# A change to a kernel

A Trainium2 kernel in raw Bass. Each change is traced through the code before it is run; then its result is given, and at the end why.

## The inputs

From the reference program:

~~~python
kernel_name = 'mk_metaformer_d4_conv_nchw384_r4_38385e'
~~~

The reference program's inputs, by name, type and shape:

~~~text
x: float32 [16, 96, 16, 16]
L0_conv_w_large: float32 [96, 1, 13, 13]
L0_conv_w_small: float32 [96, 1, 3, 3]
L0_conv_g_l: float32 [96]
L0_conv_b_l: float32 [96]
L0_conv_m_l: float32 [96]
L0_conv_v_l: float32 [96]
L0_conv_g_s: float32 [96]
L0_conv_b_s: float32 [96]
L0_conv_m_s: float32 [96]
L0_conv_v_s: float32 [96]
L0_conv_g_i: float32 [96]
L0_conv_b_i: float32 [96]
L0_conv_m_i: float32 [96]
L0_conv_v_i: float32 [96]
L0_ffn_gate_w: float32 [96, 4]
L0_ffn_gate_b: float32 [4]
L0_ffn_w1: float32 [4, 96, 384]
L0_ffn_b1: float32 [4, 384]
L0_ffn_w2: float32 [4, 384, 96]
L0_ffn_b2: float32 [4, 96]
L1_conv_Wq: float32 [96, 24]
L1_conv_q_scale: float32 [96]
L1_conv_q_bias: float32 [96]
L1_conv_Wk: float32 [96, 96]
L1_conv_k_scale: float32 [96]
L1_conv_k_bias: float32 [96]
L1_conv_Wv: float32 [192, 96]
L1_conv_v_scale: float32 [192]
L1_conv_v_bias: float32 [192]
L1_conv_Wp: float32 [24, 192]
L1_conv_p_scale: float32 [24]
L1_conv_p_bias: float32 [24]
L1_conv_Wo: float32 [96, 24]
L1_conv_o_scale: float32 [96]
L1_conv_o_bias: float32 [96]
L1_ffn_gate_w: float32 [96, 4]
L1_ffn_gate_b: float32 [4]
L1_ffn_w1: float32 [4, 96, 384]
L1_ffn_b1: float32 [4, 384]
L1_ffn_w2: float32 [4, 384, 96]
L1_ffn_b2: float32 [4, 96]
L2_conv_w_v: float32 [96, 1, 3, 3]
L2_conv_b_v: float32 [96]
L2_conv_w_q: float32 [96, 1, 3, 3]
L2_conv_b_q: float32 [96]
L2_conv_w_k: float32 [96, 1, 3, 3]
L2_conv_b_k: float32 [96]
L2_conv_w_off1: float32 [96, 1, 3, 3]
L2_conv_b_off1: float32 [96]
L2_conv_ln_g: float32 [96]
L2_conv_ln_b: float32 [96]
L2_conv_w_off2: float32 [2, 96]
L2_conv_w_out: float32 [96, 96]
L2_ffn_gate_w: float32 [96, 4]
L2_ffn_gate_b: float32 [4]
L2_ffn_w1: float32 [4, 96, 384]
L2_ffn_b1: float32 [4, 384]
L2_ffn_w2: float32 [4, 384, 96]
L2_ffn_b2: float32 [4, 96]
L3_conv_wq_dw: float32 [96, 1, 3, 3]
L3_conv_wq_bn_g: float32 [96]
L3_conv_wq_bn_b: float32 [96]
L3_conv_wq_bn_m: float32 [96]
L3_conv_wq_bn_v: float32 [96]
L3_conv_wq_pw: float32 [128, 96]
L3_conv_wkv_dw: float32 [96, 1, 3, 3]
L3_conv_wkv_bn_g: float32 [96]
L3_conv_wkv_bn_b: float32 [96]
L3_conv_wkv_bn_m: float32 [96]
L3_conv_wkv_bn_v: float32 [96]
L3_conv_wkv_pw: float32 [256, 96]
L3_conv_wo: float32 [96, 128]
L3_conv_bo: float32 [96]
L3_ffn_W1: float32 [384, 96]
L3_ffn_b1: float32 [384]
L3_ffn_W2: float32 [96, 384]
L3_ffn_b2: float32 [96]
~~~

## The kernel

This version passes the check below. Parts that the changes do not touch are left out, as marked.

~~~python
from contextlib import ExitStack
import numpy as np
import concourse.bass as bass
from concourse import mybir
F32 = mybir.dt.float32
F32R = mybir.dt.float32r
ALU = mybir.AluOpType
ACT = mybir.ActivationFunctionType
AX = mybir.AxisListType
P = 128
C = 96
CB = C + 1
NI = 16
SIDE = 16
PIX = SIDE * SIDE
NT = NI * PIX // P
HALF = C // 2
KL, KS = 13, 3
GC = P // SIDE
NG = C // GC
NE, HID = 4, 4 * C
KC = HID // P
GT = 4
GW = GT * P
HEADS, KD, DH = 6, 16, 32
# ... lines 26 to 30 left out
def wait(eng, sem, count):
    if isinstance(count, int) and count <= 0:
        return
    eng.wait_ge(sem, count)
class Chain:
    def __init__(self, eng, sem, start=0):
        self.eng, self.sem, self.start, self.n = eng, sem, start, 0
    def sync(self, ins):
        ins.then_inc(self.sem, 1)
        self.n += 1
        self.eng.wait_ge(self.sem, self.start + self.n)
# ... lines 42 to 44 left out
def layernorm_stats(dve, chain, tiles, stats, mean, var, eps, rows=P):
    n = len(tiles)
    for j, tile in enumerate(tiles):
        last = dve.bn_stats(stats[0:rows, j, :], tile)
# ... lines 49 to 56 left out
def layernorm_apply(dve, chain, tiles, outs, stats, mean, rstd, rows=P):
# ... lines 58 to 62 left out
        last = dve.tensor_scalar(out, tile, mean[0:rows, j:j + 1], rstd[0:rows, j:j + 1],
                                 ALU.subtract, ALU.mult)
    return last
class Scope:
    def __init__(self, nc, ctx, tag):
        self.nc, self.ctx, self.tag = nc, ctx, tag
    def sb(self, name, shape, dtype=F32):
        return self.ctx.enter_context(self.nc.sbuf_tensor(f"{self.tag}_{name}", shape, dtype))
    def psum(self, name, shape):
        return self.ctx.enter_context(self.nc.psum_tensor(f"{self.tag}_{name}", shape, F32))
    def sem(self, name):
        return self.nc.alloc_semaphore(name=f"{self.tag}_{name}")
# ... lines 75 to 89 left out
class WeightWork:
    def __init__(self, s, T, bank):
        self.T, self.bank = T, bank
        self.w1, self.w2 = T["l3_w1"], T["l3_w2"]
        self.w2f = self.w2[:, :, :].rearrange("p k c -> p (k c)")
# ... lines 95 to 97 left out
        self.sg = s.sb("sg", [P, 2, HID])
# ... lines 99 to 103 left out
        T, rs, mu = self.T, self.rs, self.mu
# ... lines 105 to 123 left out
    def dve_centre(self, dve, chain):
        w1, w2, mu = self.w1, self.w2, self.mu
# ... lines 126 to 131 left out
        for k in range(KC):
            part = self.w2_groups(k)
            dve.tensor_tensor(part, part, mu[:, 1, :].unsqueeze(2).broadcast_to([P, QG, R2]), ALU.subtract)
        dve.memset(w1[0:C, QG * R1:HID], 0.0)
        chain.sync(dve.memset(w2[:, :, QG * R2:C], 0.0))
        dve.sem_inc(self.centred, 1)
    def act_signs(self, act):
# ... lines 139 to 160 stand in the diff
        eye = s.sb("eye", [P, SIDE])
        eyes = s.sb("eyes", [P, NG, SIDE])
        own = s.sb("own", [P, GC])
        mhalf = s.sb("mhalf", [P, 3 * NG])
        stats = s.sb("stats", [P, NT, 6])
        mean = s.sb("mean", [P, NT])
        var = s.sb("var", [P, NT])
        rstd = s.sb("rstd", [P, NT])
        conv = s.sb("conv", [P, 2, PIX])
        back = x0[:, :, :].rearrange("p (h x) c -> p h x c", h=2)
# ... lines 171 to 176 stand in the diff
            ("mhalf_set", "v_eps", "bn_pow", "ln_var", "ln_rstd"))
        dve_step, band_done, full_done, xn_done = (s.sem(n) for n in
# ... lines 179 to 187 stand in the diff
                half = slice(h * SIDE, (h + 1) * SIDE)
                sp.dma_start(x0[:, half, :], A["x_rows"][:, half, :]).then_inc(x0_in[h], 16)
            sp.dma_start(T["ident"][:, :], A["ident"]).then_inc(ident_in, 16)
            sp.wait_ge(w_in, 64)
            load_weights(sp, T, A)
        @block.gpsimd
        def _(pool):
# ... lines 195 to 206 stand in the diff
            act.dma_start(band[:, :, :, :], A["band"]).then_inc(w_in, 16)
# ... lines 208 to 237 stand in the diff
            dve.wait_ge(bn_in, 16)
            chain.sync(dve.tensor_scalar(shift[:, :, :], bn[:, 3, :, :], BN_EPS, None, ALU.add))
            dve.sem_inc(v_eps, 1)
            tiles = [x0[:, t, :] for t in range(NT)]
            halves = [slice(h * SIDE, (h + 1) * SIDE) for h in range(2)]
            for h, half in enumerate(halves):
# ... lines 244 to 292 stand in the diff
                    g, h = 2 * g2 + k // 2, k % 2
# ... lines 294 to 327 stand in the diff
    chain.sync(dve.tensor_reduce(smax[:, :], scores, AX.X, ALU.max))
    chain.sync(dve.tensor_tensor(logit[:, :, :], scores, wide(smax[:, :]), ALU.subtract))
    dve.sem_inc(logit_done, 1)
    dve.sem_inc(gates_read, 1)
    for e in range(NE):
        dve.memset(rank[:, :, e], float(NE - 1 - e))
def choose_experts(dve, chain, F, p, exp_done, count):
    wide = lambda a: a.unsqueeze(2).broadcast_to([P, GT, NE])
    smax, prob, ge, rank, best = F.smax, F.prob, F.ge, F.rank, F.gate[:, p, :, :]
    wait(dve, exp_done, count)
# ... lines 338 to 341 left out
        last = dve.tensor_tensor(ge[:, d - 1, :, 0:NE - d], prob[:, :, 0:NE - d], prob[:, :, d:NE], ALU.is_ge)
# ... lines 343 to 345 left out
        last = dve.tensor_tensor(rank[:, :, d:NE], rank[:, :, d:NE], ahead, ALU.add)
# ... lines 347 to 356 left out
class ExpertFront:
    def __init__(self, nc, ctx):
# ... lines 359 to 361 left out
        self.xn = s.sb("xn", [P, GT, C])
        self.xt = s.sb("xt", [CB, 2, GW])
        self.xh = s.sb("xh", [CB, 2, GW], F32R)
        self.xl = s.sb("xl", [CB, 2, GW], F32R)
        self.stats = s.sb("stats", [P, GT, 6])
        self.mean, self.var, self.rstd, self.mhalf, self.smax = (s.sb(n, [P, GT]) for n in
                                                                 ("mean", "var", "rstd", "mhalf", "smax"))
        self.euler = s.sb("euler", [P, GT * NE])
        self.logit, self.prob, self.rank = (s.sb(n, [P, GT, NE]) for n in ("logit", "prob", "rank"))
        self.ge = s.sb("ge", [P, 3, GT, NE])
        self.gate = s.sb("gate", [P, 2, GT, NE])
    def begin(self, s, T, layer, tp, gp):
# ... lines 374 to 384 stand in the diff
        pool.wait_ge(self.var_done, 1)
        pool.tensor_tensor(self.rstd[:, :], self.var[:, :], self.mhalf[:, :], ALU.pow).then_inc(self.rstd_done, 1)
    def pool_exp(self, pool):
        pool.wait_ge(self.logit_done, 1)
        pool.tensor_tensor(self.prob[:, :, :], self.euler[:, :].rearrange("p (t e) -> p t e", e=NE),
                           self.logit[:, :, :], ALU.pow).then_inc(self.exp_done, 1)
    def dve_stats(self, dve, chain):
        layernorm_stats(dve, chain, [self.T["X"][:, j, :] for j in range(GT)], self.stats, self.mean, self.var, 1e-5)
        dve.sem_inc(self.var_done, 1)
    def dve_apply(self, dve, chain):
        dve.wait_ge(self.rstd_done, 1)
        layernorm_apply(dve, chain, [self.T["X"][:, j, :] for j in range(GT)], [self.xn[:, j, :] for j in range(GT)],
                        self.stats, self.mean, self.rstd).then_inc(self.xn_done, 1)
    def dve_weights(self, dve, e):
        dve.wait_ge(self.w_high, e + 1)
        dve.tensor_tensor(self.expert(self.w1l, e), self.expert(self.w1, e), self.expert(self.w1h, e).bitcast(F32),
                          ALU.subtract).then_inc(self.w_low, 1)
    def dve_low(self, dve):
        dve.wait_ge(self.xt_done, 1)
        dve.tensor_tensor(self.xl[0:C, 0, :], self.xt[0:C, 0, :], self.xh[0:C, 0, :].bitcast(F32), ALU.subtract
                          ).then_inc(self.xl_done, 1)
    def dve_logits(self, dve, chain):
        dve.wait_ge(self.gates_in, 1)
        gate_logits(dve, chain, self, self.gp.rearrange("p (t e) -> p t e", e=NE), self.logit_done, self.gates_read)
    def dve_gates(self, dve, chain):
        choose_experts(dve, chain, self, 0, self.exp_done, 1)
    def act_weights(self, act, e):
        if e == 0:
            act.wait_ge(self.loaded, 64)
        act.activation(self.expert(self.w1h, e), self.expert(self.w1, e), ACT.Copy).then_inc(self.w_high, 1)
    def act_tokens(self, act):
        act.wait_ge(self.turned, 1)
        act.activation(self.xh[0:C, 0, :], self.tp[0:C, :], ACT.Copy)
        act.activation(self.xt[0:C, 0, :], self.tp[0:C, :], ACT.Copy).then_inc(self.xt_done, 1)
    def pe_turn(self, pe):
        pe.wait_ge(self.xn_done, 1)
        for j in range(GT):
            last = pe.transpose(self.tp[0:C, j * P:(j + 1) * P], self.xn[:, j, :], self.T["ident"][:, :])
        last.then_inc(self.turned, 1)
# ... lines 424 to 440 left out
class ThirdFront:
# ... lines 442 to 444 left out
        self.xn = s.sb("xn", [P, 2, 4, C])
        self.xp = s.sb("xp", [C, 2, 2 * PAD, PAD])
        self.stats = s.sb("stats", [P, NT, 6])
        self.diff, self.mean, self.var, self.rstd, self.mhalf = (s.sb(n, [P, NT]) for n in
                                                                 ("diff", "mean", "var", "rstd", "mhalf"))
    def begin(self, s, T, tp, bank):
        self.T, self.tp = T, tp
        self.consts, self.var_done, self.rstd_done, self.xn_done, self.turned, self.step = (
            s.sem(f"next_{n}") for n in ("consts", "var_done", "rstd_done", "xn_done", "turned", "step"))
        return self
# ... lines 455 to 466 left out
    def pool_rstd(self, pool):
        pool.wait_ge(self.var_done, 1)
        for part in (slice(0, GT), slice(GT, NT - GT)):
            pool.tensor_tensor(self.rstd[:, part], self.var[:, part], self.mhalf[:, part], ALU.pow
                               ).then_inc(self.rstd_done, 1)
# ... lines 472 to 484 left out
    def dve_weights(self, dve, chain):
        pass
    def pe_turn(self, pe):
        pe.wait_ge(self.xn_done, 1)
        for t in range(4):
            ins = pe.transpose(self.tp[0:C, t * P:(t + 1) * P], self.xn[:, 0, t, :], self.T["ident"][:, :])
        ins.then_inc(self.turned, 1)
    def pe_weights(self, pe):
        pass
    def act_tokens(self, act):
        act.wait_ge(self.consts, 2)
        act.wait_ge(self.turned, 1)
        act.activation(self.xp[:, 0, :, :].rearrange("c (i y) x -> c i y x", i=2)[:, :, 1:SIDE + 1, 1:SIDE + 1],
                       self.tp[0:C, :].rearrange("c (i y x) -> c i y x", i=2, x=SIDE), ACT.Copy)
class FourthFront:
    def __init__(self, nc, ctx):
        s = Scope(nc, ctx, "fourth")
        self.inv = s.sb("inv", [C, 2])
        self.shift = s.sb("shift", [C, 2])
        self.wqt = s.sb("wqt", [C, KS * KS, INNER])
        self.cq = s.sb("cq", [INNER, 1])
        self.xn = s.sb("xn", [P, 2, 2, C])
        self.xp = s.sb("xp", [C, 2, PAD, PAD])
        self.stats = s.sb("stats", [P, NT, 6])
        self.diff, self.mean, self.var, self.rstd, self.mhalf = (s.sb(n, [P, NT]) for n in
                                                                 ("diff", "mean", "var", "rstd", "mhalf"))
    def begin(self, s, T, tp, bank):
        self.T, self.tp, self.bank = T, tp, bank
        (self.consts, self.var_done, self.rstd_done, self.xn_done, self.turned, self.folded, self.vw_in, self.step) = (
            s.sem(f"next_{n}") for n in ("consts", "var_done", "rstd_done", "xn_done", "turned", "folded", "vw_in",
                                         "step"))
        return self
    def pool_weights(self, pool):
        taps, bn, wq = self.T["l3_taps"], self.T["l3_bn"], self.T["l3_wq"]
        inv, shift = self.inv, self.shift
        TAPS = KS * KS
        chain = Chain(pool, self.consts)
# ... lines 522 to 533 left out
    def pool_rstd(self, pool):
        pool.wait_ge(self.var_done, 1)
        for part in (slice(0, GT), slice(GT, NT - GT)):
            pool.tensor_tensor(self.rstd[:, part], self.var[:, part], self.mhalf[:, part], ALU.pow
                               ).then_inc(self.rstd_done, 1)
# ... lines 539 to 551 left out
    def dve_weights(self, dve, chain):
        dve.wait_ge(self.vw_in, 1)
        dve.tensor_copy(self.cq[:, :], self.bank[:, C:C + 1])
        dve.tensor_copy(self.T["l3_wkv"][:, 2 * INNER:2 * INNER + C], self.bank[0:C, 0:C])
    def pe_turn(self, pe):
        pe.wait_ge(self.xn_done, 1)
        for t in range(2):
            ins = pe.transpose(self.tp[0:C, t * P:(t + 1) * P], self.xn[:, 0, t, :], self.T["ident"][:, :])
        ins.then_inc(self.turned, 1)
# ... lines 561 to 565 left out
    def act_tokens(self, act):
        act.wait_ge(self.folded, 1)
        act.wait_ge(self.turned, 1)
        act.activation(self.xp[:, 0, 1:SIDE + 1, 1:SIDE + 1],
                       self.tp[0:C, 0:PIX].rearrange("c (y x) -> c y x", x=SIDE), ACT.Copy)
def moe(nc, T, A, layer, follow=None):
    w1, w2, gw, b2 = T["moe"][layer]
    X, ident, F = T["X"], T["ident"], T["front"]
    w1h, w1l, xn, xt, xh, xl, gate = F.w1h, F.w1l, F.xn, F.xt, F.xh, F.xl, F.gate
    STEPS = NT // GT
    UPS = 4
    with ExitStack() as ctx:
        s = Scope(nc, ctx, f"moe{layer}")
        hid = s.sb("hid", [P, NE * KC, GW])
        up = [s.psum(f"up{i}", [P, 512]) for i in range(UPS)]
        tp = s.psum("tp", [P, 512])
# ... lines 582 to 593 stand in the diff
        def steps(eng, step):
            step(0, 0, False)
# ... lines 596 to 599 left out
        if layer == 0:
            @block.sync
            def _(sp):
                for n in range(1, 3):
                    load_expert_weights(sp, T, A, n)
                for h in range(2):
                    half = slice(h * NT // 2, (h + 1) * NT // 2)
                    rows = T["scratch"][h * (NI // 2) * PIX:(h + 1) * (NI // 2) * PIX, :]
                    sp.wait_ge(added, NE * STEPS // 2 * (h + 1))
                    sp.dma_start(rows.rearrange("(p x) c -> p x c", x=SIDE), X[:, half, :]).then_inc(T["stored"][h], 16)
                    sp.wait_ge(T["stored"][h], 16)
                    sp.dma_start(X[:, half, :], rows.rearrange("(t p) c -> p t c", p=P)).then_inc(T["reread"][h], 16)
# ... lines 612 to 623 stand in the diff
            def rstd_of(g):
                pool.wait_ge(var_done, g)
                pool.tensor_tensor(F.rstd[:, :], F.var[:, :], F.mhalf[:, :], ALU.pow).then_inc(rstd_done, 1)
            def exp_of(g):
                pool.wait_ge(logit_done, g)
                pool.tensor_tensor(F.prob[:, :, :], F.euler[:, :].rearrange("p (t e) -> p t e", e=NE),
                                   F.logit[:, :, :], ALU.pow).then_inc(exp_done, 1)
# ... lines 631 to 633 left out
            if follow:
                pool.wait_ge(exp_done, STEPS - 1)
                follow.pool_rstd(pool)
        @block.vector
        def _(dve):
# ... lines 639 to 670 left out
            def step(g, p, last):
                chain = Chain(dve, dve_step, base + g * EACH)
                begun = follow if last else None
                ahead = Chain(dve, follow.step) if begun else None
                if begun:
# ... lines 676 to 681 stand in the diff
                if begun:
                    begun.dve_tokens(dve, ahead)
# ... lines 684 to 686 left out
                if not last:
                    low_of(g + 1, 1 - p)
                    logits_of(g + 1, chain)
                    if follow and not (isinstance(g, int) and g == 0):
                        follow.dve_group(dve, g - 1)
                    choose_experts(dve, chain, F, 1 - p, exp_done, g + 1)
                if begun:
                    begun.dve_weights(dve, ahead)
# ... lines 695 to 712 stand in the diff
            def gelus(g, e):
                for k in range(KC):
# ... lines 715 to 718 left out
                    act.activation(hid[:, n, :], up[n % UPS][:, :], ACT.Gelu).then_inc(hid_done, 1)
            def turned_out(g, p):
# ... lines 721 to 734 stand in the diff
                gelus(g, 2)
                if not last:
# ... lines 737 to 744 left out
        def _(pe):
            def turn(g):
                wait(pe, xn_done, g)
                wait(pe, xt_done, g - 1)
                for j in range(GT):
                    last = pe.transpose(tp[0:C, j * P:(j + 1) * P], xn[:, j, :], ident[:, :])
                last.then_inc(turned, 1)
# ... lines 752 to 758 left out
            def ups(g, p, e):
                if e == 0:
                    wait(pe, xl_done, g)
                for k in range(KC):
# ... lines 763 to 767 left out
                    pe.matmul(bank, w1h[:, n, :], xl[:, p, :], start=False, stop=True).then_inc(up_done, 1)
            def downs(g, e):
# ... lines 770 to 774 left out
                        last = pe.matmul(dn[e % 2][:, j * C:(j + 1) * C], hid[:, n, j * P:(j + 1) * P], w2[:, n, :],
                                         start=(k == 0), stop=(k == KC - 1))
# ... lines 777 to 784 stand in the diff
                    if e == NE - 2 and last and follow:
                        pe.wait_ge(xt_done, STEPS - 1)
# ... lines 787 to 791 left out
                    if e == NE - 2 and not last:
                        turn(g + 1)
                if not last:
                    ups(g + 1, 1 - p, 0)
# ... lines 796 to 805 stand in the diff
                stay_awake(pe, up[0], ident, 4)
                for cols in (C, 2 * C, GW):
                    for _ in range(6):
                        pe.matmul(up[0][:, 0:cols], w1h[:, 0, :], xh[:, 0, 0:cols], start=True, stop=True)
def l1_attention(nc, T, A):
    X, ident = T["X"], T["ident"]
    H, NB = HEADS, NI
# ... lines 813 to 816 left out
    with ExitStack() as ctx:
# ... lines 818 to 824 left out
        xn = s.sb("xn", [P, 2, 2, P])
        xi = s.sb("xi", [P, RX, PIX])
        xs = s.sb("xs", [P, RX2, PIX], F32R)
        xl = s.sb("xl", [P, RX2, PIX], F32R)
# ... lines 829 to 838 left out
        stats = s.sb("stats", [P, NT, 6])
        diff = s.sb("diff", [P, NT])
        mean = s.sb("mean", [P, NT])
        var = s.sb("var", [P, NT])
        rstd = s.sb("rstd", [P, NT])
        mhalf = s.sb("mhalf", [P, NT])
# ... lines 845 to 853 left out
        S = {n: s.sem(n) for n in names}
        F = T["front"].begin(s, T, 1, m1, m1[:, 0:GT * NE])
        block = ctx.enter_context(nc.Block())
        FIRST, SECOND = 8, NT // 2
# ... lines 858 to 870 left out
                pool.tensor_tensor(rstd[:, part], var[:, part], mhalf[:, part], ALU.pow).then_inc(S["rstd_done"], 1)
# ... lines 872 to 875 left out
                pool.tensor_copy(xn[:, b % 2, :, C:CT], xn[:, b % 2, :, C - DS:C]).then_inc(S["xn_done"], 1)
# ... lines 877 to 915 left out
                dve.sem_inc(S["var_done"], 1)
# ... lines 917 to 1028 left out
            def tokens_out(b):
                wait(act, S["tok_in"], b + 1)
                wait(act, S["unit_in"], 3 * (b - RX2 + 1))
                wait(act, S["y_in"], b - RX + 1)
                act.activation(xs[:, b % RX2, :], m3[:, 0:PIX], ACT.Copy)
                act.activation(xi[:, b % RX, :], m3[:, 0:PIX], ACT.Copy).then_inc(S["x_high"], 1)
# ... lines 1035 to 1246 left out
def l2_conv(nc, T, A):
    X, ident = T["X"], T["ident"]
    TAPS = KS * KS
    NP = NI // 2
# ... lines 1251 to 1253 left out
    BATCHES = ((0, NT - GT), (NT - GT, NT))
    B = T["third"]
    diag, xn, xp, stats, diff, mean, var, rstd, mhalf = (B.diag, B.xn, B.xp, B.stats, B.diff, B.mean, B.var, B.rstd,
                                                         B.mhalf)
    with ExitStack() as ctx:
        s = Scope(nc, ctx, "l2c")
        taps, bias, lnp, woff, og, coord, mask, mask2, wout = (
            T[f"l2_{n}"] for n in ("taps", "bias", "lnp", "woff", "ref", "coord", "mask", "mask2", "wout"))
        val = s.sb("val", [C, 2, ROWS, SIDE])
        off = s.sb("off", [C, KP2])
        on = s.sb("on", [P, C])
# ... lines 1265 to 1273 left out
        at = s.sb("at", [BLK, 2, N3, KPIX])
# ... lines 1275 to 1280 left out
        tp, qp, ky, fp, vp, vb, mix0, mix1 = (s.psum(n, [P, 512]) for n in
                                              ("tp", "qp", "ky", "fp", "vp", "vb", "mix0", "mix1"))
# ... lines 1283 to 1290 left out
        S = {n: s.sem(n) for n in names}
        F = T["front"].begin(s, T, 2, tp, tp[:, 0:GT * NE])
# ... lines 1293 to 1302 left out
                pool.tensor_tensor(rstd[:, part], var[:, part], mhalf[:, part], ALU.pow).then_inc(S["rstd_done"], 1)
# ... lines 1304 to 1354 left out
                dve.sem_inc(S["var_done"], 1)
            def normalise(p):
                wait(dve, S["rstd_done"], next(n for n, (lo, hi) in enumerate(BATCHES) if 4 * p < hi))
                wait(dve, S["turned"], p - 1)
                for t in range(4):
                    n = 4 * p + t
                    ins = dve.tensor_scalar(xn[:, p % 2, t, :], X[:, n, :], mean[:, n:n + 1], rstd[:, n:n + 1],
                                            ALU.subtract, ALU.mult)
                ins.then_inc(S["xn_done"], 1)
# ... lines 1364 to 1401 left out
            dve.sem_inc(S["xn_done"], 1)
# ... lines 1403 to 1439 left out
            def tokens_out(p):
                wait(act, S["turned"], p + 1)
                wait(act, S["q_in"], p - 1)
                wait(act, S["val_done"], p - 1)
                act.activation(images(p)[:, :, 1:SIDE + 1, 1:SIDE + 1],
                               tp[0:C, :].rearrange("c (i y x) -> c i y x", i=2, x=SIDE), ACT.Copy
                               ).then_inc(S["xp_done"], 1)
# ... lines 1447 to 1520 left out
            def turn(p):
                wait(pe, S["xn_done"], p + 1)
                wait(pe, S["xp_done"], p)
                for t in range(4):
                    ins = pe.transpose(tp[0:C, t * P:(t + 1) * P], xn[:, p % 2, t, :], ident[:, :])
                ins.then_inc(S["turned"], 1)
# ... lines 1527 to 1551 left out
            def turn_back(p):
                wait(pe, S["on_done"], p + 1)
                pe.transpose(og_ps, on[:, :], ident[:, :]).then_inc(S["og_in"], 1)
# ... lines 1555 to 1603 left out
            pe.sem_inc(S["turned"], 1)
# ... lines 1605 to 1660 left out
    return eng.tensor_scalar(out, X[:, n, :], N["mean"][:, n:n + 1], N["rstd"][:, n:n + 1], ALU.subtract, ALU.mult)
def l3_conv(nc, T, A):
# ... lines 1663 to 1665 left out
    FIRST = NT - GT
    with ExitStack() as ctx:
        s = Scope(nc, ctx, "l3c")
        taps, bn, wq, wkv, wvt, wo, bo, mask = (T[f"l3_{n}"] for n in
                                                ("taps", "bn", "wq", "wkv", "wvt", "wo", "bo", "mask"))
        B = T["fourth"]
        shift, wqt, cq, xn, xp, stats, diff, mean, var, rstd, mhalf = (
            B.shift, B.wqt, B.cq, B.xn, B.xp, B.stats, B.diff, B.mean, B.var, B.rstd, B.mhalf)
# ... lines 1674 to 1684 left out
        tp, qp, qt, kv0, kv1, pp, zp, yp = (s.psum(n, [P, 512]) for n in
                                            ("tp", "qp", "qt", "kv0", "kv1", "pp", "zp", "yp"))
# ... lines 1687 to 1690 left out
        S = {n: s.sem(n) for n in names}
# ... lines 1692 to 1695 left out
        def _(pool):
            N = T["norm"]
# ... lines 1698 to 1700 left out
                pool.tensor_tensor(rstd[:, part], var[:, part], mhalf[:, part], ALU.pow).then_inc(S["rstd_done"], 1)
# ... lines 1702 to 1727 left out
            pool.tensor_tensor(N["rstd"][:, 0:TG], N["var"][:, 0:TG], N["mhalf"][:, 0:TG], ALU.pow
                               ).then_inc(S["first_rstd"], 1)
        @block.vector
        def _(dve):
# ... lines 1732 to 1745 left out
                dve.sem_inc(S["var_done"], 1)
# ... lines 1747 to 1785 left out
            N = T["norm"]
# ... lines 1787 to 1789 left out
            dve.sem_inc(S["xn_done"], 2)
# ... lines 1791 to 1800 left out
                    dve.tensor_scalar(minus[:, :], ident[:, :], -1.0, None, ALU.mult).then_inc(S["consts"], 1)
# ... lines 1802 to 1824 left out
                normalise_tile(dve, N, N["xn"][:, 0, n, :], X, n)
        @block.scalar
        def _(act):
            def tokens_out(b):
                wait(act, S["turned"], b + 1)
                wait(act, S["q_in"], b - 1)
                wait(act, S["ykv_done"], b - 1)
                act.activation(xp[:, b % 2, 1:SIDE + 1, 1:SIDE + 1],
                               tp[0:C, 0:PIX].rearrange("c (y x) -> c y x", x=SIDE), ACT.Copy
                               ).then_inc(S["xp_done"], 1)
# ... lines 1835 to 1867 left out
            def turn(b):
                wait(pe, S["xn_done"], b + 1)
                wait(pe, S["xp_done"], b)
                for t in range(2):
                    ins = pe.transpose(tp[0:C, t * P:(t + 1) * P], xn[:, b % 2, t, :], ident[:, :])
                ins.then_inc(S["turned"], 1)
# ... lines 1874 to 1917 left out
            pe.sem_inc(S["turned"], 1)
# ... lines 1919 to 1938 left out
def l3_ffn(nc, T, A, out):
# ... lines 1940 to 1944 left out
    with ExitStack() as ctx:
        s = Scope(nc, ctx, "l3f")
        w1, w2, b2 = T["l3_w1"], T["l3_w2"], T["l3_b2"]
        inv_qb = s.sb("inv_qb", [2, P])
        N = T["norm"]
        kv, m0, xn = T["l3_kv"], T["l3_m0"], N["xn"]
# ... lines 1951 to 1973 left out
        BATCHES = ((TG, 2 * TG), (2 * TG, 3 * TG), (3 * TG, QT))
# ... lines 1975 to 2110 left out
            def tokens_out(g):
                wait(act, S["turned"], g + 1)
                wait(act, S["up_in"], MS * (g - 1))
                act.activation(xt[0:C, g % 2, 0:512], tp[0][0:C, :], ACT.Copy)
                act.activation(xt[0:C, g % 2, 512:TOKS], tp[1][0:C, 0:TB], ACT.Copy).then_inc(S["xt_done"], 1)
# ... lines 2116 to 2143 left out
        def _(pe):
# ... lines 2145 to 2151 left out
            def turn(g):
                wait(pe, S["xn_done"], g)
                wait(pe, S["xt_done"], g)
                for j in range(TG):
                    ins = pe.transpose(tp[j // 4][0:C, (j % 4) * P:(j % 4 + 1) * P], xn[:, g % 2, j, :], ident[:, :])
                ins.then_inc(S["turned"], 1)
# ... lines 2158 to 2195 left out
def build(nc, A, out):
    with ExitStack() as ctx:
        s = Scope(nc, ctx, "all")
        T = {"X": s.sb("X", [P, NT, C]), "ident": s.sb("ident", [P, P])}
        T["scratch"] = nc.dram_tensor("conv_scratch", [NT * P, C], F32).ap()
# ... lines 2201 to 2204 left out
            T[name] = s.sb(name, [C, 2 * INNER + C] if name == "l3_wkv" else shape)
        T["late_in"] = s.sem("late_in")
        T["stored"] = [s.sem(f"stored{h}") for h in range(2)]
# ... lines 2208 to 2215 stand in the diff
            T["third"] = ThirdFront(nc, third)
            moe(nc, T, A, 1, T["third"])
            nc.clear_and_free_semaphores(nc.allocated_since(before))
# ... lines 2219 to 2231 left out
def layouts(v):
# ... lines 2233 to 2238 left out
    def band(w):
# ... lines 2240 to 2250 left out
    bn = np.stack([np.stack([v[f"L0_conv_{a}_{b}"] for b in "lsi"]) for a in "gbmv"])
    bn = np.transpose(bn.reshape(4, 3, NG, GC), (3, 0, 1, 2))
    A["bn"] = np.ascontiguousarray(np.repeat(bn, SIDE, axis=0))
    A["eye"] = np.tile(np.eye(SIDE, dtype=f), (GC, 1))
    A["own"] = np.repeat(np.eye(GC, dtype=f), SIDE, axis=0)
    for n in range(3):
        g = lambda name: v[f"L{n}_ffn_{name}"]
        w1 = np.concatenate([np.transpose(g("w1"), (1, 0, 2)).reshape(C, NE * HID), g("b1").reshape(1, -1)])
# ... lines 2259 to 2269 left out
    def rows(w, bias):
# ... lines 2271 to 2277 left out
    scale = np.ones((P, 2, HEADS * KD), f)
# ... lines 2279 to 2336 left out
~~~

## The check

Each version is built for the chip and then run in the instruction-level simulator with its race detector on. The run must end, and the outputs must be finite and agree with the reference within bounds. A version can fail by a data race, a semaphore race, a deadlock, NaN or inf, wrong values, a read of memory that it has not written, or a refusal by the build. The simulator fills memory that was never written with NaN and refuses most reads of bytes that still belong to an earlier tile. The race detector takes semaphore waits and drains, with what follows from them, as order. Queue order serves between TensorE's matmuls and transposes, except in the row-tile case below; on another engine it does not order a compute instruction's write after an earlier compute instruction's read, whatever the distance. It also counts as data races, when nothing orders them, two engines on one PSUM bank and 32-partition quadrant, reads included; two matmuls from different row tiles of one tiling mode into one bank and quadrant; and two Pool instructions in which different Q7 cores both read or both write the same 16 partitions, the cores being counted from each operand's start partition. A wait on an engine's compute instruction covers its earlier compute instructions. Most reads of SBUF or PSUM bytes last written under another tensor's name are refused, padding included.

## Change 1, to the kernel above

~~~diff
--- before.py
+++ after.py
@@ -139,22 +139,26 @@
         act.wait_ge(self.centred, 1)
         act.activation(self.sg[0:C, 0, :], self.w1[0:C, :], ACT.Sign)
         act.activation(self.sg[:, 1, 0:KC * C], self.w2f, ACT.Sign).then_inc(self.signs, 1)
-    def dve_binarise(self, dve, chain):
+    def dve_differences(self, dve, chain):
         w1, w2f, sg = self.w1, self.w2f, self.sg
         dve.wait_ge(self.signs, 1)
         dve.tensor_tensor(sg[0:C, 0, :], sg[0:C, 0, :], w1[0:C, :], ALU.subtract)
         chain.sync(dve.tensor_tensor(sg[:, 1, 0:KC * C], sg[:, 1, 0:KC * C], w2f, ALU.subtract))
+    def dve_binarise(self, dve, chain):
+        w1, w2f, sg = self.w1, self.w2f, self.sg
         dve.tensor_tensor(w1[0:C, :], w1[0:C, :], sg[0:C, 0, :], ALU.add)
         dve.tensor_tensor(w2f, w2f, sg[:, 1, 0:KC * C], ALU.add)
 def l0_conv(nc, T, A):
     with ExitStack() as ctx:
         s = Scope(nc, ctx, "l0c")
         x0 = T["X"]
+        RF, FIRST = 6, 3
+        CHUNKS = (0, 2 * GC, 6 * GC, C)
         xn = s.sb("xn", [P, 2, C, SIDE])
         xt = s.sb("xt", [P, NG, NI, SIDE])
         band = s.sb("band", [P, NG, KL, SIDE])
         band_s = s.sb("band_s", [P, NG, KS, SIDE])
-        full = s.sb("full", [P, NG * KL, GC, SIDE])
+        full = s.sb("full", [P, RF, KL, GC, SIDE])
         bn = s.sb("bn", [P, 4, 3, NG])
         inv = s.sb("inv", [P, 3, NG])
         shift = s.sb("shift", [P, 3, NG])
@@ -171,6 +175,7 @@
         tp = [s.psum(f"tp{i}", [P, 512]) for i in range(2)]
         cp = [s.psum(f"cp{i}", [P, 512]) for i in range(2)]
         bp = [s.psum(f"bp{i}", [P, 512]) for i in range(2)]
+        front_tp = s.psum("front_tp", [P, 512])
         x0_in = [s.sem(f"x0_in{h}") for h in range(2)]
         bn_in, w_in, ident_in = (s.sem(n) for n in ("bn_in", "w_in", "ident_in"))
         mhalf_set, v_eps, bn_pow, ln_var, ln_rstd = (s.sem(n) for n in
@@ -179,9 +184,16 @@
             ("dve_step", "band_done", "full_done", "xn_done"))
         turned, xt_done, conv_done, conv_out, back_done, back_out = (s.sem(n) for n in
             ("turned", "xt_done", "conv_done", "conv_out", "back_done", "back_out"))
-        FG = 3
         work = WeightWork(s, T, tp[0])
+        F = T["front"].begin(s, T, 0, front_tp, None)
         block = ctx.enter_context(nc.Block())
+        SPLIT = NG - 2
+        PIECES = [(g, 0, 2) for g in range(SPLIT)] + [(g, h, h + 1) for h in range(2) for g in range(SPLIT, NG)]
+        NP = len(PIECES)
+        TURN_AFTER = {0: 1, 1: 2, 2: 3, 4: 4, 6: 5}
+        def piece_cols(n):
+            g, lo, hi = PIECES[n]
+            return slice(lo * P, hi * P)
         @block.sync
         def _(sp):
             for h in range(2):
@@ -195,12 +207,18 @@
             pool.memset(mhalf[:, :], -0.5).then_inc(mhalf_set, 1)
             pool.wait_ge(mhalf_set, 1)
             pool.wait_ge(v_eps, 1)
-            pool.tensor_tensor(inv[:, :, :], shift[:, :, :], mhalf[:, :].rearrange("p (k g) -> p k g", k=3),
-                               ALU.pow).then_inc(bn_pow, 1)
+            halves = mhalf[:, :].rearrange("p (k g) -> p k g", k=3)
+            def factors(lo, hi):
+                pool.tensor_tensor(inv[:, :, lo:hi], shift[:, :, lo:hi], halves[:, :, lo:hi], ALU.pow
+                                   ).then_inc(bn_pow, 1)
+            factors(0, FIRST)
             for h in range(2):
                 half = slice(h * SIDE, (h + 1) * SIDE)
                 pool.wait_ge(ln_var, h + 1)
                 pool.tensor_tensor(rstd[:, half], var[:, half], mhalf[:, 0:SIDE], ALU.pow).then_inc(ln_rstd, 1)
+            factors(FIRST, NG)
+            F.pool_consts(pool)
+            F.pool_rstd(pool)
         @block.scalar
         def _(act):
             act.dma_start(bn[:, :, :, :], A["bn"]).then_inc(bn_in, 16)
@@ -208,30 +226,42 @@
             act.dma_start(band_s[:, :, :, :], A["band_s"]).then_inc(w_in, 16)
             act.dma_start(eye[:, :], A["eye"]).then_inc(w_in, 16)
             act.dma_start(own[:, :], A["own"]).then_inc(w_in, 16)
-            def fill(chunk):
-                groups = slice(chunk * FG, (chunk + 1) * FG)
-                rows = slice(chunk * FG * KL, (chunk + 1) * FG * KL)
+            def fill(g):
+                act.wait_ge(band_done, 1 if g < FIRST else 2)
+                if g >= RF:
+                    act.wait_ge(conv_done, g - RF + 1)
                 for k in range(GC):
-                    last = act.activation(full[:, rows, k, :], band[:, groups, :, :].rearrange("p g r x -> p (g r) x"),
-                                          ACT.Copy, scale=own[:, k:k + 1])
+                    last = act.activation(full[:, g % RF, :, k, :], band[:, g, :, :], ACT.Copy, scale=own[:, k:k + 1])
                 last.then_inc(full_done, 1)
-            act.wait_ge(band_done, 1)
-            fill(0)
-            for g2 in range(NG // 2):
+            def tokens_out(g2):
                 act.wait_ge(turned, g2 + 1)
                 act.activation(xt[:, 2 * g2:2 * g2 + 2, :, :].rearrange("p g i r -> p (g i r)"), tp[g2 % 2][:, :],
                                ACT.Copy).then_inc(xt_done, 1)
-            act.wait_ge(band_done, 2)
+            def conv_copy(n):
+                g, lo, hi = PIECES[n]
+                cols = piece_cols(n)
+                act.wait_ge(conv_done, n + 1)
+                if n >= 2:
+                    act.wait_ge(back_done, n - 1)
+                act.activation(conv[:, n % 2, cols], cp[g % 2][:, cols], ACT.Identity, bias=shift[:, 0, g:g + 1]
+                               ).then_inc(conv_out, 1)
+            fill(0)
+            tokens_out(0)
             fill(1)
-            for g in range(NG):
-                act.wait_ge(conv_done, g + 1)
-                if g >= 2:
-                    act.wait_ge(back_done, g - 1)
-                act.activation(conv[:, g % 2, :], cp[g % 2][:, 0:PIX], ACT.Identity,
-                               bias=shift[:, 0, g:g + 1]).then_inc(conv_out, 1)
-                if g in (1, 3):
-                    fill(2 + g // 2)
-            work.act_signs(act)
+            fill(2)
+            for n in range(NP):
+                if n in TURN_AFTER:
+                    tokens_out(TURN_AFTER[n])
+                conv_copy(n)
+                if n + 3 < NG:
+                    fill(n + 3)
+                if 4 <= n < 4 + NE:
+                    F.act_weights(act, n - 4)
+                if n == 8:
+                    F.act_consts(act)
+                if n == SPLIT + 1:
+                    work.act_signs(act)
+            F.act_tokens(act)
         @block.vector
         def _(dve):
             chain = Chain(dve, dve_step)
@@ -244,49 +274,72 @@
                 dve.wait_ge(x0_in[h], 16)
                 layernorm_stats(dve, chain, tiles[half], stats[:, half, :], mean[:, half], var[:, half], 1e-6)
                 dve.sem_inc(ln_var, 1)
-            dve.wait_ge(bn_pow, 1)
-            chain.sync(dve.tensor_tensor(inv[:, :, :], inv[:, :, :], bn[:, 0, :, :], ALU.mult))
-            chain.sync(dve.tensor_tensor(shift[:, :, :], bn[:, 2, :, :], inv[:, :, :], ALU.mult))
-            chain.sync(dve.tensor_tensor(shift[:, :, :], bn[:, 1, :, :], shift[:, :, :], ALU.subtract))
-            chain.sync(dve.tensor_tensor(shift[:, 0, :], shift[:, 0, :], shift[:, 1, :], ALU.add))
-            chain.sync(dve.tensor_tensor(shift[:, 0, :], shift[:, 0, :], shift[:, 2, :], ALU.add))
-            dve.wait_ge(w_in, 64)
-            def merge_bands(lo, hi):
-                gs, n = slice(lo, hi), hi - lo
+                chain.sync(dve.tensor_tensor(mean[:, half], stats[:, half, 1], stats[:, half, 4], ALU.add))
+                chain.sync(dve.tensor_scalar(mean[:, half], mean[:, half], 0.5, None, ALU.mult))
+            def merge_bands(n, lo, hi):
+                gs, k = slice(lo, hi), hi - lo
+                dve.wait_ge(bn_pow, n + 1)
+                i, h = inv[:, :, gs], shift[:, :, gs]
+                chain.sync(dve.tensor_tensor(i, i, bn[:, 0, :, gs], ALU.mult))
+                chain.sync(dve.tensor_tensor(h, bn[:, 2, :, gs], i, ALU.mult))
+                chain.sync(dve.tensor_tensor(h, bn[:, 1, :, gs], h, ALU.subtract))
+                chain.sync(dve.tensor_tensor(shift[:, 0, gs], shift[:, 0, gs], shift[:, 1, gs], ALU.add))
+                chain.sync(dve.tensor_tensor(shift[:, 0, gs], shift[:, 0, gs], shift[:, 2, gs], ALU.add))
+                dve.wait_ge(w_in, 64)
                 bv = band[:, gs, :, :].rearrange("p g r x -> p g (r x)")
                 sv = band_s[:, gs, :, :].rearrange("p g r x -> p g (r x)")
-                dve.tensor_tensor(bv, bv, inv[:, 0, gs].unsqueeze(2).broadcast_to([P, n, KL * SIDE]), ALU.mult)
-                dve.tensor_tensor(sv, sv, inv[:, 1, gs].unsqueeze(2).broadcast_to([P, n, KS * SIDE]), ALU.mult)
-                chain.sync(dve.tensor_tensor(eyes[:, gs, :], eye[:, :].unsqueeze(1).broadcast_to([P, n, SIDE]),
-                                             inv[:, 2, gs].unsqueeze(2).broadcast_to([P, n, SIDE]), ALU.mult))
+                dve.tensor_tensor(bv, bv, inv[:, 0, gs].unsqueeze(2).broadcast_to([P, k, KL * SIDE]), ALU.mult)
+                dve.tensor_tensor(sv, sv, inv[:, 1, gs].unsqueeze(2).broadcast_to([P, k, KS * SIDE]), ALU.mult)
+                chain.sync(dve.tensor_tensor(eyes[:, gs, :], eye[:, :].unsqueeze(1).broadcast_to([P, k, SIDE]),
+                                             inv[:, 2, gs].unsqueeze(2).broadcast_to([P, k, SIDE]), ALU.mult))
                 mid = (KL - KS) // 2
                 inner = band[:, gs, mid:mid + KS, :].rearrange("p g r x -> p g (r x)")
                 chain.sync(dve.tensor_tensor(inner, inner, sv, ALU.add))
                 chain.sync(dve.tensor_tensor(band[:, gs, KL // 2, :], band[:, gs, KL // 2, :], eyes[:, gs, :],
                                              ALU.add))
                 dve.sem_inc(band_done, 1)
-            merge_bands(0, FG)
-            for h, half in enumerate(halves):
-                dve.wait_ge(ln_rstd, h + 1)
-                layernorm_apply(dve, chain, tiles[half], [xn[:, h, :, t] for t in range(SIDE)],
-                                stats[:, half, :], mean[:, half], rstd[:, half]).then_inc(xn_done, 1)
-            merge_bands(FG, NG)
-            for g in range(NG):
-                dve.wait_ge(back_done, g + 1)
-                x = back[:, :, :, GC * g:GC * (g + 1)]
-                dve.tensor_tensor(x, bp[g % 2][:, 0:PIX].rearrange("p (h c x) -> p h x c", h=2, x=SIDE), x, ALU.add
-                                  ).then_inc(back_out, 1)
-                if g == NG - 7:
+            def normalise(c):
+                lo, hi = CHUNKS[c], CHUNKS[c + 1]
+                for h, half in enumerate(halves):
+                    wide = lambda a: a[:, half].unsqueeze(1).broadcast_to([P, hi - lo, SIDE])
+                    if c == 0:
+                        dve.wait_ge(ln_rstd, h + 1)
+                    out = xn[:, h, lo:hi, :]
+                    chain.sync(dve.tensor_tensor(out, x0[:, half, lo:hi].rearrange("p t c -> p c t"), wide(mean),
+                                                 ALU.subtract))
+                    last = dve.tensor_tensor(out, out, wide(rstd), ALU.mult)
+                last.then_inc(xn_done, 1)
+            merge_bands(0, 0, FIRST)
+            for c in range(len(CHUNKS) - 1):
+                normalise(c)
+            merge_bands(1, FIRST, NG)
+            def add_back(n):
+                g, lo, hi = PIECES[n]
+                dve.wait_ge(back_done, n + 1)
+                x = back[:, lo:hi, :, GC * g:GC * (g + 1)]
+                dve.tensor_tensor(x, bp[n % 2][:, piece_cols(n)].rearrange("p (h c x) -> p h x c", h=hi - lo, x=SIDE), x,
+                                  ALU.add).then_inc(back_out, 1)
+            for n in range(NP):
+                add_back(n)
+                if n == NG - 6:
                     work.dve_sums(dve, chain)
-                if g == NG - 3:
+                if 6 <= n < 6 + NE:
+                    F.dve_weights(dve, n - 6)
+                if n == NG - 3:
                     work.dve_centre(dve, chain)
-            work.dve_binarise(dve, chain)
+                if n == SPLIT + 1:
+                    dve.wait_ge(back_out, n + 1)
+                    F.dve_stats(dve, chain)
+                    work.dve_differences(dve, chain)
+                    F.dve_apply(dve, chain)
+                if n == SPLIT + 2:
+                    work.dve_binarise(dve, chain)
+            F.dve_low(dve)
         @block.tensor
         def _(pe):
             ident = T["ident"]
-            pe.wait_ge(ident_in, 16)
-            pe.wait_ge(xn_done, 2)
-            for g2 in range(NG // 2):
+            def turn(g2):
+                pe.wait_ge(xn_done, next(c for c in range(len(CHUNKS)) if CHUNKS[c] >= 2 * GC * (g2 + 1)))
                 if g2 >= 2:
                     pe.wait_ge(xt_done, g2 - 1)
                 for k in range(4):
@@ -294,34 +347,42 @@
                     last = pe.transpose(tp[g2 % 2][:, k * P:(k + 1) * P], xn[:, h, GC * g:GC * (g + 1), :]
                                         .rearrange("p c x -> p (c x)"), ident[:, :])
                 last.then_inc(turned, 1)
-            def conv_group(g):
+            def conv_piece(n):
+                g, first, end = PIECES[n]
+                images = slice(first * NI // 2, end * NI // 2)
                 pe.wait_ge(xt_done, g // 2 + 1)
-                pe.wait_ge(full_done, g // FG + 1)
-                if g >= 2:
-                    pe.wait_ge(conv_out, g - 1)
+                pe.wait_ge(full_done, g + 1)
+                if n >= 2:
+                    pe.wait_ge(conv_out, n - 1)
                 out = cp[g % 2][:, 0:PIX].rearrange("p (i r) -> p i r", r=SIDE)
                 order = [KL // 2] + [r for r in range(KL) if r != KL // 2]
-                for n, r in enumerate(order):
+                for m, r in enumerate(order):
                     d = r - KL // 2
                     lo, hi = max(0, -d), min(SIDE, SIDE - d)
-                    last = pe.matmul(out[:, :, lo:hi], full[:, g * KL + r, :, :].rearrange("p c x -> p (c x)"),
-                                     xt[:, g, :, lo + d:hi + d], start=(n == 0), stop=(n == KL - 1))
+                    last = pe.matmul(out[:, images, lo:hi], full[:, g % RF, r, :, :].rearrange("p c x -> p (c x)"),
+                                     xt[:, g, images, lo + d:hi + d], start=(m == 0), stop=(m == KL - 1))
                 last.then_inc(conv_done, 1)
-            def turn_back(g):
-                pe.wait_ge(conv_out, g + 1)
-                if g >= 2:
-                    pe.wait_ge(back_out, g - 1)
-                for h in range(2):
-                    last = pe.transpose(bp[g % 2][:, h * P:(h + 1) * P], conv[:, g % 2, h * P:(h + 1) * P],
+            def turn_back(n):
+                g, first, end = PIECES[n]
+                pe.wait_ge(conv_out, n + 1)
+                if n >= 2:
+                    pe.wait_ge(back_out, n - 1)
+                for h in range(first, end):
+                    last = pe.transpose(bp[n % 2][:, h * P:(h + 1) * P], conv[:, n % 2, h * P:(h + 1) * P],
                                         ident[:, :])
                 last.then_inc(back_done, 1)
-            conv_group(0)
-            for g in range(NG):
-                if g + 1 < NG:
-                    conv_group(g + 1)
-                turn_back(g)
-                if g == NG - 4:
+            pe.wait_ge(ident_in, 16)
+            turn(0)
+            for n in range(NP):
+                conv_piece(n)
+                if n in TURN_AFTER:
+                    turn(TURN_AFTER[n])
+                if n >= 1:
+                    turn_back(n - 1)
+                if n == NG - 3:
                     work.pe_means(pe)
+            F.pe_turn(pe)
+            turn_back(NP - 1)
 def gate_logits(dve, chain, F, scores, logit_done, gates_read):
     wide = lambda a: a.unsqueeze(2).broadcast_to([P, GT, NE])
     smax, logit, rank = F.smax, F.logit, F.rank
@@ -374,11 +435,21 @@
         self.T, self.tp, self.gp = T, tp, gp
         self.w1, _, self.gw, _ = T["moe"][layer]
         self.loaded = T["moe_in"][layer]
-        (self.var_done, self.rstd_done, self.xn_done, self.turned, self.xt_done, self.xl_done, self.w_high, self.w_low,
+        (self.consts, self.var_done, self.rstd_done, self.xn_done, self.turned, self.xt_done, self.xl_done, self.w_high, self.w_low,
          self.gates_in, self.gates_read, self.logit_done, self.exp_done) = (
-            s.sem(f"front_{n}") for n in ("var_done", "rstd_done", "xn_done", "turned", "xt_done", "xl_done", "w_high",
+            s.sem(f"front_{n}") for n in ("consts", "var_done", "rstd_done", "xn_done", "turned", "xt_done", "xl_done", "w_high",
                                           "w_low", "gates_in", "gates_read", "logit_done", "exp_done"))
         return self
+    def pool_consts(self, pool):
+        pool.memset(self.mhalf[:, :], -0.5)
+        pool.memset(self.euler[:, :], float(np.e)).then_inc(self.consts, 1)
+        pool.wait_ge(self.consts, 1)
+        pool.memset(self.xt[C:CB, :, :], 1.0).then_inc(self.consts, 1)
+        pool.wait_ge(self.consts, 2)
+    def act_consts(self, act):
+        act.wait_ge(self.consts, 2)
+        act.activation(self.xh[C:CB, :, :], self.xt[C:CB, :, :], ACT.Copy)
+        act.activation(self.xl[C:CB, :, :], self.xt[C:CB, :, :], ACT.Copy, scale=0.0)
     def expert(self, t, e):
         return t[:, e * KC:(e + 1) * KC, :]
     def pool_rstd(self, pool):
@@ -582,12 +653,13 @@
         gp = s.psum("gp", [P, 512])
         dn = [s.psum(f"dn{i}", [P, 512]) for i in range(2)]
         scores = gp[:, 0:GT * NE]
-        names = ("consts", "var_done", "rstd_done", "logit_done", "exp_done", "dve_step", "xn_done", "turned",
+        names = ("var_done", "rstd_done", "logit_done", "exp_done", "dve_step", "xn_done", "turned",
                  "xt_done", "xl_done", "gates_in", "gates_read", "up_done", "hid_done", "down_done", "added")
-        (consts, var_done, rstd_done, logit_done, exp_done, dve_step, xn_done, turned, xt_done, xl_done, gates_in,
+        (var_done, rstd_done, logit_done, exp_done, dve_step, xn_done, turned, xt_done, xl_done, gates_in,
          gates_read, up_done, hid_done, down_done, added) = (s.sem(n) for n in names)
+        first_step = s.sem("first_step")
         if layer == 0:
-            F.begin(s, T, 0, tp, scores)
+            F.gp = scores
         if follow:
             follow.begin(s, T, tp, gp)
         block = ctx.enter_context(nc.Block())
@@ -612,12 +684,6 @@
         @block.gpsimd
         def _(pool):
             if layer == 0:
-                pool.memset(F.mhalf[:, :], -0.5)
-                pool.memset(F.euler[:, :], float(np.e)).then_inc(consts, 1)
-                pool.wait_ge(consts, 1)
-                pool.memset(xt[C:CB, :, :], 1.0).then_inc(consts, 1)
-                pool.wait_ge(consts, 2)
-                F.pool_rstd(pool)
                 F.pool_exp(pool)
             if follow:
                 follow.pool_weights(pool)
@@ -676,6 +742,8 @@
                     begun.dve_sums(dve, ahead, g - 1)
                 if not last:
                     stats_of(g + 1, chain)
+                if layer == 0 and isinstance(g, int) and g == 0:
+                    F.dve_gates(dve, first)
                 bias_sums(g, p, 0, NE // 2, chain)
                 if not last:
                     apply_of(g + 1, chain)
@@ -695,18 +763,11 @@
                 expert_sum(g, p, 2, chain)
                 expert_sum(g, p, 3, chain)
                 assert chain.n == (2 * NE if last else EACH), chain.n
-            chain = Chain(dve, dve_step)
+            first = Chain(dve, first_step)
             if layer == 0:
-                F.dve_stats(dve, chain)
-                F.dve_apply(dve, chain)
-                for e in range(NE):
-                    F.dve_weights(dve, e)
-                    if e == 0:
-                        F.dve_low(dve)
-                F.dve_logits(dve, chain)
-                F.dve_gates(dve, chain)
+                F.dve_logits(dve, first)
             dve.wait_ge(T["moe_in"][layer], 64)
-            base = chain.n
+            base = 0
             steps(dve, step)
         @block.scalar
         def _(act):
@@ -721,14 +782,6 @@
                 wait(act, turned, g)
                 act.activation(xh[0:C, p, :], tp[0:C, :], ACT.Copy)
                 act.activation(xt[0:C, p, :], tp[0:C, :], ACT.Copy).then_inc(xt_done, 1)
-            if layer == 0:
-                act.wait_ge(consts, 2)
-                act.activation(xh[C:CB, :, :], xt[C:CB, :, :], ACT.Copy)
-                act.activation(xl[C:CB, :, :], xt[C:CB, :, :], ACT.Copy, scale=0.0)
-                F.act_weights(act, 0)
-                F.act_tokens(act)
-                for e in range(1, NE):
-                    F.act_weights(act, e)
             gelus(0, 0)
             def step(g, p, last):
                 gelus(g, 1)
@@ -777,8 +830,6 @@
                 last.then_inc(down_done, 1)
             def step(g, p, last):
                 for e in range(1, NE):
-                    if layer == 0 and isinstance(g, int) and g == 0:
-                        wait(pe, F.w_low, e + 1)
                     ups(g, p, e)
                     if e == NE - 1 and not last:
                         gates(g + 1, 1 - p)
@@ -796,10 +847,7 @@
                 downs(g, NE - 1)
             pe.wait_ge(T["moe_in"][layer], 64)
             if layer == 0:
-                F.pe_turn(pe)
                 F.pe_gates(pe)
-                pe.wait_ge(F.w_low, 1)
-                pe.wait_ge(F.xl_done, 1)
             ups(0, 0, 0)
             steps(pe, step)
             if follow:
@@ -2208,8 +2256,8 @@
         T["reread"] = [s.sem(f"reread{h}") for h in range(2)]
         T["moe_in"] = [s.sem(f"moe_in{n}") for n in range(3)]
         before = nc.snapshot_sems()
+        T["front"] = ExpertFront(nc, ctx)
         l0_conv(nc, T, A)
-        T["front"] = ExpertFront(nc, ctx)
         moe(nc, T, A, 0)
         l1_attention(nc, T, A)
         with ExitStack() as third:
~~~

### Trace

1. Hunks in order.
 - `dve_binarise` splits into `dve_differences` and `dve_binarise` (`sg`, `w1`, `w2f`).
 - `full` becomes a ring of `RF` = 6 groups. `front_tp` adds a PSUM bank, and `F.begin` moves into l0.
 - `PIECES`, `TURN_AFTER` and `piece_cols` are new.
 - Pool: `inv` in two parts, then `pool_consts` and `pool_rstd`.
 - ACT: fill per group, interleaved turns, `act_weights`, `act_consts`, `act_tokens`.
 - DVE: `mean` formed early, `merge_bands` per part, `normalise` per chunk, `add_back` per piece, and the front's DVE work.
 - PE: `turn`, `conv_piece`, `turn_back`, `pe_turn`.
 - `begin` gains `consts`. moe loses that work, gains `first_step`, and moves `dve_gates` into step 0. `ExpertFront` is built before `l0_conv`.

2. Space. Old `full` is 12·13·8·16·4 = 79872 bytes per partition, the new one 39936. The printed front tensors are about 14.5 KiB, and `w1h`/`w1l` (left out) hold NE·KC·P = 1536 fp32 each if shaped as `expert` slices them, 12 KiB together. That is below the 39 KiB released. PSUM: tp 2, cp 2, bp 2, front_tp 1 = 7 of 8 banks. moe's eight (4 up, tp, gp, 2 dn) come after l0's scope has closed. Closed.

3. Constants. NG = 12, SPLIT = 10, so pieces 0–9 are whole groups, 10 = (10,0,1), 11 = (11,0,1), 12 = (10,1,2), 13 = (11,1,2), and NP = 14. Group and piece parity agree for all 14, so `cp[g % 2]` and `conv[:, n % 2]` alternate together.

4. Batch-norm factors. `factors(0, FIRST)` makes bn_pow 1 and the second call makes it 2. Does DVE write `shift` while Pool still reads it? `merge_bands(0)` writes columns 0:3; the later Pool call reads 3:12. `merge_bands(1)` waits bn_pow 2. Pool waits ln_var 1 and 2 before the second call, and DVE raises both before any merge. No cycle, no overlap.

5. Means and normalise. `mean` is rewritten from stats entries 1 and 4, synced twice per half; Pool reads only `var`. In `normalise`, out is [P, c, 16], the x0 view is [P, c, 16], and mean and rstd broadcast to that. The subtract is synced before the in-place multiply. xn_done rises once per chunk, on h=1's multiply, which covers h=0's. `turn(0)` needs 1, turns 1 and 2 need 2 (CHUNKS[2] = 48), turns 3–5 need 3. Could `add_back` overwrite x0 too early on the same engine? Every subtract was waited on by `chain.sync` beforehand. Closed.

6. Filling. `fill(g)` writes slot g % 6. fill(6) waits conv_done 1, fill(11) waits 6; those pieces are whole groups 0–5. Pieces 12 and 13 reread slots 4 and 5, last filled by groups 10 and 11. `conv_piece(n)` waits full_done g+1. `shift[:, 0, g]` for g ≥ 3 is covered because ACT passed band_done 2 in fill(3) before conv_copy(3).

7. First trips.
 - PE: turn(0), conv_piece(0) (xt_done 1, full_done 1), turn(1).
 - ACT: fill(0), tokens_out(0), fill(1), fill(2), tokens_out(1), conv_copy(0), fill(3).
 - PE: conv_piece(1), turn(2) with xt_done ≥ 1, turn_back(0) after conv_out 1.
 - At n=2, conv_piece needs xt_done 2, which tokens_out(1) gives, and turn(3) needs xt_done 2.
 
 No engine waits on a later item of another.

8. Middle trip n=6: conv_piece(6) needs xt_done 4, full_done 7 (ACT n=3) and conv_out 5; turn(5) needs xt_done 4; turn_back(5) needs conv_out 6 and back_out 4. DVE n=6 then runs `dve_sums` and `dve_weights(0)`, whose w_high 1 comes from ACT n=4. `pe_means` at n=9 writes tp[0], whose last turn, 4, was copied out by xt_done 5, waited on at conv_piece(8).

9. Last trips.
 - PE n=12: conv_piece(12) starts a group in cp[0] columns 128:256. The Trainium skill's PSUM page says the first matmul clears bits over the whole bank, not data; piece 10 is finished and its copy is waited on by conv_out 11. turn_back(11) follows.
 - DVE n=11: add_back(11), back_out 12, dve_stats, differences, apply. X tiles 0–3 lie in half 0, complete after piece 11; pieces 12 and 13 write only tiles 16–31.
 - ACT n=11: `act_signs` waits centred, raised at DVE n=9, which needs back_done 10 from PE n=10.
 - pe_turn waits xn_done from `dve_apply`, which needs signs and Pool's rstd. Neither needs turn_back(13).
 - add_back(12) needs turn_back(12), issued before pe_turn; add_back(13) needs turn_back(13) after it.
 
 No cycle.

10. Banks. bp[n % 2] is rewritten after back_out n-1, cp after conv_out n-1. ACT reads front_tp after turned 1, and PE then writes bp only. No shared bank in flight.

11. Pool constants. `mhalf` and `euler` are waited on by consts 1, and the `xt` row at partition 96 by consts 2. So the Pool memset counted from another start partition is apart from its neighbours. `act_consts` waits consts 2, and writes partition 96 while tokens write 0:96.

12. moe. The F.w_low and F.xl_done waits on PE are gone. What orders `w1l` and `xl`? l0's block ends before moe's block, and layer 1 already reads the tiles that `l1_attention` prepared, with those waits only under `layer == 0`. So the printed design rests on block ends being joins. Tile names are unchanged, as F outlives both. `F.gp = scores` is set before `pe_gates`.

13. Chains. `first` counts only on first_step and `base` is 0 on dve_step, so `assert chain.n` is untouched by dve_gates. `dve_gates` waits F.exp_done, and `pool_exp` heads Pool's queue, released by `dve_logits` before the steps. Pool's exp_of(1) overwrites `prob` only after logits_of(1), later on DVE than dve_gates. PE's gates(1) follows turn(1), which needs apply_of(1), after dve_logits.

14. Is `gate[:, 0]` complete when `bias_sums(0, 0, ...)` reads it straight after `choose_experts`? Formerly `stats_of` stood between them. The Vector page says that the DRAIN after each op does not make a same-engine read-after-write safe. The last lines of choose_experts (347–356) are left out, so whether they end in `chain.sync` is not shown. Other DVE sequences here, such as `merge_bands`, sync the results that they read next through `chain`. This stays open, without a printed fault.

15. Weighing. No printed line gives a failure: ring reuse, piece order, PSUM reuse and chain counts hold. The riskiest new access is `dve_stats` reading X while pieces 12 and 13 are outstanding, closed by `dve.wait_ge(back_out, n + 1)` and the disjoint half. A residual data race is possible at step 14. Forecast: it passes.

Verdict before the run: it passes the check (chance of passing: 77 in 100).

### Result

The version passed the check. It also gave the right result on a Trainium2 chip.

## Why change 1 passed

A near version failed with a data race:

~~~text
RaceCondition: Serialization hazard (Pool instruction with Q7 core 6 writing SBUF partitions 96-111 then Pool instruction with Q7 core 0 writing SBUF partitions 96-111): the earlier instruction is Pool instruction #12 and engine Pool is only synchronized with Pool instructions through #5 when the current instruction issues; two Q7 cores both reading, or both writing, the same 16 SBUF partitions at the same time can corrupt data and hang the Pool engine (seen on trn2 hardware). Make the Pool engine wait for the earlier instruction's completion before it issues the current one.
Earlier instruction:
[cut]
~~~

From that version to this one:

~~~diff
--- before.py
+++ after.py
@@ -443,9 +443,10 @@
     def pool_consts(self, pool):
         pool.memset(self.mhalf[:, :], -0.5)
-        pool.memset(self.euler[:, :], float(np.e))
+        pool.memset(self.euler[:, :], float(np.e)).then_inc(self.consts, 1)
+        pool.wait_ge(self.consts, 1)
         pool.memset(self.xt[C:CB, :, :], 1.0).then_inc(self.consts, 1)
-        pool.wait_ge(self.consts, 1)
+        pool.wait_ge(self.consts, 2)
     def act_consts(self, act):
-        act.wait_ge(self.consts, 1)
+        act.wait_ge(self.consts, 2)
         act.activation(self.xh[C:CB, :, :], self.xt[C:CB, :, :], ACT.Copy)
         act.activation(self.xl[C:CB, :, :], self.xt[C:CB, :, :], ACT.Copy, scale=0.0)
~~~

The place that could most easily break is `pool_consts`, now run inside l0's Pool block. Its memsets of `mhalf` and `euler` cover all 128 partitions from start 0, so core 6 writes partitions 96–111. `pool.memset(self.xt[C:CB, :, :], 1.0)` starts at partition 96, and with cores counted from the operand's start its core 0 writes partition 96, in the same group of 16. The rule, from the message: Pool must wait for the earlier instruction's completion before issuing such a one.

Here `pool.memset(self.euler[:, :], float(np.e)).then_inc(self.consts, 1)` followed by `pool.wait_ge(self.consts, 1)` supplies that wait, and a wait on an engine's compute instruction covers its earlier compute instructions, so `mhalf` and the preceding `factors` call are covered too. The closing wait for 2 does the same for the full-height `pow` in `pool_rstd`, and `act_consts` must then wait for 2.

The near version incremented only on the `xt` memset and waited after it. Its message names core 6 then core 0, both writing partitions 96–111; the earlier one, #12, is likely the `euler` memset, as the listing is cut. The GPSIMD page agrees that consecutive Pool instructions are no barrier between cores.

The trace in hindsight. The forecast was right, and step 11 decided it: it closes the `xt` memset against its neighbours by the wait on `consts` 1, though it does not spell out cores 6 and 0.

Step 8 holds where it says "conv_piece(6) needs xt_done 4, full_done 7 (ACT n=3)": `fill(n + 3)` for group 6 runs at n=3 and full_done 7 is its increment. Its next claim holds too: tp[0]'s last turn 4 is "waited on at conv_piece(8)" by xt_done 5, which `g // 2 + 1` confirms. Step 2's "about 14.5 KiB" is a little high: the printed front tensors come to 14576 bytes per partition, about 14.2 KiB, which changes nothing. On recount, no other step is off.

Step 14 rested on left-out lines of `choose_experts`; the pass settles that doubt for the checker. Step 2's weight-tile size rested on an assumed shape.

To carry over. When Pool work is moved or added, compare each operand's start partition with its Pool neighbours': if a full-height instruction adjoins one starting at partition 96, look for a completion wait between them on both sides.
